# Inlining of the low-part split of u and the FFN residual add into the Vector and GpSimd step functions

A Trainium2 kernel in raw Bass, reviewed for correctness before it was run.

## The reference

~~~python
import numpy as np
import jax
import jax.numpy as jnp
def _softmax(x, axis=-1):
    return jax.nn.softmax(x, axis=axis)
def _gelu(x):
    return jax.nn.gelu(x, approximate=True)
def _silu(x):
    return jax.nn.silu(x)
def _sigmoid(x):
    return jax.nn.sigmoid(x)
def _layernorm(x, axis=-1, eps=1e-05):
    m = jnp.mean(x, axis=axis, keepdims=True)
    v = jnp.var(x, axis=axis, keepdims=True)
    return (x - m) / jnp.sqrt(v + eps)
def _scatter_add(tgt, idx, src, axis=0):
    return tgt.at[idx].add(src)
def _segment_sum(src, seg, n):
    return jax.ops.segment_sum(src, seg, n)
kernel_name = 'mk_decoder_postln_d1_seqx_r8_41d2c4'
def setup_inputs(seed: int=0):
    np.random.seed(seed)
    _w = jnp.asarray
    def _rec_inputs():
        import jax
        import jax.numpy as jnp
        _rk = jax.random.key(seed)
        x = -0.000125 + 0.9999 * jax.random.normal(jax.random.fold_in(_rk, 1), (32, 64, 512), jnp.float32)
        _lenS = 64 - jax.random.randint(jax.random.fold_in(_rk, 7), (32,), 0, max(1, 64 // 4) + 1, jnp.int32)
        _lenS2 = 64 - jax.random.randint(jax.random.fold_in(_rk, 8), (32,), 0, max(1, 64 // 4) + 1, jnp.int32)
        _ctx_4096P = jax.random.normal(jax.random.fold_in(_rk, 11), (32, 16, 512), jnp.float32)
        _ctx_4096c = jax.random.dirichlet(jax.random.fold_in(_rk, 511), 0.3 * jnp.ones((16,), jnp.float32), (32, 64))
        _ctx_4096t = jnp.einsum('bsk,bkd->bsd', _ctx_4096c, _ctx_4096P)
        _ctx_4096t = _ctx_4096t * jax.lax.rsqrt(jnp.mean(jnp.square(_ctx_4096t)) + 1e-12) * 0.953939
        ctx_4096 = -1.52775e-05 + 0.999936 * (_ctx_4096t + 0.3 * jax.random.normal(jax.random.fold_in(_rk, 611), (32, 64, 512), jnp.float32))
        return (x, ctx_4096)
    x, ctx_4096 = _rec_inputs()
    def _L0_attn_setup():
        import jax, jax.numpy as jnp
        import numpy as np
        NUM_Q_HEADS = 32
        NUM_KV_GROUPS = 8
        HEAD_SIZE = 128
        ROPE_THETA = 10000.0
        def _rope_cos_sin(T, dim, dtype=jnp.float32):
            freqs = 1.0 / ROPE_THETA ** (jnp.arange(0, dim, 2, dtype=jnp.float32) / dim)
            angle = jnp.arange(T, dtype=jnp.float32)[:, None] * freqs[None, :]
            return (jnp.cos(angle).astype(dtype), jnp.sin(angle).astype(dtype))
        def _apply_rope(x, cos, sin):
            xr = x[..., 0::2]
            xi = x[..., 1::2]
            or_ = xr * cos - xi * sin
            oi_ = xr * sin + xi * cos
            out = jnp.stack([or_, oi_], axis=-1)
            return out.reshape(x.shape)
        key = jax.random.key(seed)
        ks = jax.random.split(key, 5)
        B, T, C = (2, 128, 512)
        H, G, D = (NUM_Q_HEADS, NUM_KV_GROUPS, HEAD_SIZE)
        s = 1.0 / np.sqrt(C)
        return {'x': jax.random.normal(ks[0], (B, T, C), dtype=jnp.float32), 'Wq': jax.random.normal(ks[1], (C, H * D), dtype=jnp.float32) * s, 'Wk': jax.random.normal(ks[2], (C, G * D), dtype=jnp.float32) * s, 'Wv': jax.random.normal(ks[3], (C, G * D), dtype=jnp.float32) * s, 'Wo': jax.random.normal(ks[4], (H * D, C), dtype=jnp.float32) * (1.0 / np.sqrt(H * D)), 'bo': jnp.zeros((C,), dtype=jnp.float32)}
    _L0_attn_all = _L0_attn_setup()
    _L0_attn_in = {k: v for k, v in _L0_attn_all.items() if k in ('Wq', 'Wk', 'Wv', 'Wo', 'bo')}
    del _L0_attn_all
    def _L0_xattn_setup():
        import jax, jax.numpy as jnp
        import numpy as np
        NUM_HEADS = 8
        def _proj(W, b, x):
            return jnp.einsum('oi,bil->bol', W, x) + b[:, None]
        key = jax.random.key(seed)
        ks = jax.random.split(key, 11)
        B, D, L = (16, 64, 512)
        s = 1.0 / np.sqrt(D).astype(np.float32)
        return {'x_query': jax.random.normal(ks[0], (B, D, L), jnp.float32), 'x_key': jax.random.normal(ks[1], (B, D, L), jnp.float32), 'x_value': jax.random.normal(ks[2], (B, D, L), jnp.float32), 'Wq': jax.random.normal(ks[3], (D, D), jnp.float32) * s, 'bq': jax.random.normal(ks[4], (D,), jnp.float32) * 0.01, 'Wk': jax.random.normal(ks[5], (D, D), jnp.float32) * s, 'bk': jax.random.normal(ks[6], (D,), jnp.float32) * 0.01, 'Wv': jax.random.normal(ks[7], (D, D), jnp.float32) * s, 'bv': jax.random.normal(ks[8], (D,), jnp.float32) * 0.01, 'Wo': jax.random.normal(ks[9], (D, D), jnp.float32) * s, 'bo': jax.random.normal(ks[10], (D,), jnp.float32) * 0.01}
    _L0_xattn_all = _L0_xattn_setup()
    _L0_xattn_in = {k: v for k, v in _L0_xattn_all.items() if k in ('Wq', 'bq', 'Wk', 'bk', 'Wv', 'bv', 'Wo', 'bo')}
    del _L0_xattn_all
    def _L0_ffn_setup():
        import jax, jax.numpy as jnp
        import numpy as np
        @jax.custom_vjp
        def ste_sign(w):
            return jnp.sign(w)
        def _ste_fwd(w):
            return (jnp.sign(w), w)
        def _ste_bwd(w, g):
            mask = ((w > -1) & (w < 1)).astype(g.dtype)
            return (g * mask,)
        ste_sign.defvjp(_ste_fwd, _ste_bwd)
        key = jax.random.key(seed)
        k = jax.random.split(key, 6)
        B, S, H, O, E = (4, 256, 512, 512, 8)
        return {'x': jax.random.normal(k[0], (B, S, H), dtype=jnp.float32), 'weight': jax.random.normal(k[1], (O, H), dtype=jnp.float32) * 0.02, 'bias': jax.random.normal(k[2], (O,), dtype=jnp.float32) * 0.02, 'gate_w': jax.random.normal(k[3], (E, H), dtype=jnp.float32) * 0.02, 'in_channel_scale': jax.random.normal(k[4], (E, H), dtype=jnp.float32), 'out_channel_scale': jax.random.normal(k[5], (E, O), dtype=jnp.float32)}
    _L0_ffn_all = _L0_ffn_setup()
    _L0_ffn_in = {k: v for k, v in _L0_ffn_all.items() if k in ('weight', 'bias', 'gate_w', 'in_channel_scale', 'out_channel_scale')}
    del _L0_ffn_all
    return {'x': x, 'ctx_4096': ctx_4096, 'L0_attn_Wq': _L0_attn_in['Wq'], 'L0_attn_Wk': _L0_attn_in['Wk'], 'L0_attn_Wv': _L0_attn_in['Wv'], 'L0_attn_Wo': _L0_attn_in['Wo'], 'L0_attn_bo': _L0_attn_in['bo'], 'L0_xattn_Wq': _L0_xattn_in['Wq'], 'L0_xattn_bq': _L0_xattn_in['bq'], 'L0_xattn_Wk': _L0_xattn_in['Wk'], 'L0_xattn_bk': _L0_xattn_in['bk'], 'L0_xattn_Wv': _L0_xattn_in['Wv'], 'L0_xattn_bv': _L0_xattn_in['bv'], 'L0_xattn_Wo': _L0_xattn_in['Wo'], 'L0_xattn_bo': _L0_xattn_in['bo'], 'L0_ffn_weight': _L0_ffn_in['weight'], 'L0_ffn_bias': _L0_ffn_in['bias'], 'L0_ffn_gate_w': _L0_ffn_in['gate_w'], 'L0_ffn_in_channel_scale': _L0_ffn_in['in_channel_scale'], 'L0_ffn_out_channel_scale': _L0_ffn_in['out_channel_scale']}
def reference(x, ctx_4096, L0_attn_Wq, L0_attn_Wk, L0_attn_Wv, L0_attn_Wo, L0_attn_bo, L0_xattn_Wq, L0_xattn_bq, L0_xattn_Wk, L0_xattn_bk, L0_xattn_Wv, L0_xattn_bv, L0_xattn_Wo, L0_xattn_bo, L0_ffn_weight, L0_ffn_bias, L0_ffn_gate_w, L0_ffn_in_channel_scale, L0_ffn_out_channel_scale):
    import jax
    import jax.numpy as jnp
    def _L0_attn_ref(x, Wq, Wk, Wv, Wo, bo):
        import jax, jax.numpy as jnp
        import numpy as np
        NUM_Q_HEADS = 32
        NUM_KV_GROUPS = 8
        HEAD_SIZE = 128
        ROPE_THETA = 10000.0
        def _rope_cos_sin(T, dim, dtype=jnp.float32):
            freqs = 1.0 / ROPE_THETA ** (jnp.arange(0, dim, 2, dtype=jnp.float32) / dim)
            angle = jnp.arange(T, dtype=jnp.float32)[:, None] * freqs[None, :]
            return (jnp.cos(angle).astype(dtype), jnp.sin(angle).astype(dtype))
        def _apply_rope(x, cos, sin):
            xr = x[..., 0::2]
            xi = x[..., 1::2]
            or_ = xr * cos - xi * sin
            oi_ = xr * sin + xi * cos
            out = jnp.stack([or_, oi_], axis=-1)
            return out.reshape(x.shape)
        B, T, C = x.shape
        H, G, D = (NUM_Q_HEADS, NUM_KV_GROUPS, HEAD_SIZE)
        rep = H // G
        q = (x @ Wq).reshape(B, T, H, D).transpose(0, 2, 1, 3)
        k = (x @ Wk).reshape(B, T, G, D).transpose(0, 2, 1, 3)
        v = (x @ Wv).reshape(B, T, G, D).transpose(0, 2, 1, 3)
        cos, sin = _rope_cos_sin(T, D)
        q = _apply_rope(q, cos, sin)
        k = _apply_rope(k, cos, sin)
        qg = q.reshape(B, G, rep, T, D)
        scores = jnp.einsum('bgrtd,bgsd->bgrts', qg, k) * D ** (-0.5)
        causal = jnp.tril(jnp.ones((T, T), dtype=bool))
        scores = jnp.where(causal, scores, -jnp.inf)
        probs = jax.nn.softmax(scores, axis=-1)
        out = jnp.einsum('bgrts,bgsd->bgrtd', probs, v)
        out = out.reshape(B, H, T, D).transpose(0, 2, 1, 3).reshape(B, T, H * D)
        return out @ Wo + bo
    def _L0_xattn_ref(x_query, x_key, x_value, Wq, bq, Wk, bk, Wv, bv, Wo, bo):
        import jax, jax.numpy as jnp
        import numpy as np
        NUM_HEADS = 8
        def _proj(W, b, x):
            return jnp.einsum('oi,bil->bol', W, x) + b[:, None]
        B, D, L = x_query.shape
        h = NUM_HEADS
        Lh = L // h
        q = _proj(Wq, bq, x_query)
        k = _proj(Wk, bk, x_key)
        v = _proj(Wv, bv, x_value)
        qh = q.reshape(B, D, h, Lh).transpose(2, 0, 1, 3)
        kh = k.reshape(B, D, h, Lh).transpose(2, 0, 1, 3)
        vh = v.reshape(B, D, h, Lh).transpose(2, 0, 1, 3)
        scale = 1.0 / jnp.sqrt(jnp.asarray(Lh, x_query.dtype))
        scores = jnp.einsum('hbdk,hbek->hbde', qh, kh) * scale
        p = jax.nn.softmax(scores, axis=-1)
        xh = jnp.einsum('hbde,hbek->hbdk', p, vh)
        x = xh.transpose(1, 2, 0, 3).reshape(B, D, L)
        return _proj(Wo, bo, x)
    def _L0_ffn_ref(x, weight, bias, gate_w, in_channel_scale, out_channel_scale):
        import jax, jax.numpy as jnp
        import numpy as np
        @jax.custom_vjp
        def ste_sign(w):
            return jnp.sign(w)
        def _ste_fwd(w):
            return (jnp.sign(w), w)
        def _ste_bwd(w, g):
            mask = ((w > -1) & (w < 1)).astype(g.dtype)
            return (g * mask,)
        ste_sign.defvjp(_ste_fwd, _ste_bwd)
        B, S, H = x.shape
        xf = x.reshape(-1, H)
        router_logits = xf @ gate_w.T
        routing = jax.nn.softmax(router_logits.astype(jnp.float32), axis=1).astype(x.dtype)
        in_scale = routing @ in_channel_scale
        out_scale = routing @ out_channel_scale
        wb = ste_sign(weight)
        out = xf * in_scale @ wb.T * out_scale + bias
        return out.reshape(B, S, -1)
    x = _layernorm(x + _L0_attn_ref(x, L0_attn_Wq, L0_attn_Wk, L0_attn_Wv, L0_attn_Wo, L0_attn_bo), axis=-1)
    x = _layernorm(x + _L0_xattn_ref(x, ctx_4096, ctx_4096, L0_xattn_Wq, L0_xattn_bq, L0_xattn_Wk, L0_xattn_bk, L0_xattn_Wv, L0_xattn_bv, L0_xattn_Wo, L0_xattn_bo), axis=-1)
    x = _layernorm(x + _L0_ffn_ref(x, L0_ffn_weight, L0_ffn_bias, L0_ffn_gate_w, L0_ffn_in_channel_scale, L0_ffn_out_channel_scale), axis=-1)
    return x
_drawn_inputs = setup_inputs
def setup_inputs(seed=0):
    import zlib
    import numpy as np
    out = dict(_drawn_inputs(seed))
    spreads = {'L0_attn_bo': (0.0, 0.1)}
    factors = {'L0_xattn_bq': 23.243,
     'L0_xattn_bk': 21.416,
     'L0_xattn_bv': 43.519,
     'L0_xattn_bo': 64.0,
     'L0_ffn_bias': 8.0}
    for name, (base, spread) in spreads.items():
        noise = np.random.default_rng([zlib.crc32(name.encode()), seed]).standard_normal(out[name].shape)
        drawn = base * np.exp(spread * noise) if base else spread * noise
        out[name] = jnp.asarray(drawn.astype(out[name].dtype))
    for name, factor in factors.items():
        out[name] = (out[name] * factor).astype(out[name].dtype)
    return out
~~~

## The kernel before

This version passed the check below.

Parts that the change does not touch are left out, as marked.

~~~python
from contextlib import ExitStack
import concourse.bass as bass
import numpy as np
from concourse import mybir
ALU = mybir.AluOpType
ACT = mybir.ActivationFunctionType
AX_X = mybir.AxisListType.X
F32 = mybir.dt.float32
F32R = mybir.dt.float32r
P = 128
BANK = 512
B, T, C = 32, 64, 512
TOKENS = B * T
G, REP, D = 8, 4, 128
KT = C // P
CHUNK = 512
CHUNKS = TOKENS // CHUNK
PAIRS = CHUNK // P
TILES = TOKENS // P
GCOLS = (REP + 2) * D
XH, LH = 8, 64
E = 8
PART = 32
PARTS = 3 * PART
EPS = 1e-5
ATTN_SCALE = float(D) ** -0.5
CROSS_SCALE = float(LH) ** -0.5
MASKED = -1e38
PROJ_TILES = REP + 2
ROPE_TILES = REP + 1
COS, SIN, MASK, IDENT, CONSTS = 0, T, 2 * T, 3 * T, 3 * T + P
BANK_PROJ, BANK_SCORE, BANK_TURN, BANK_ACC = 0, 2, 4, 6
(BANK_K, BANK_DIAG, _, BANK_IN, BANK_V, BANK_OUT, BANK_X2, BANK_MIX,
 BANK_SIGN, BANK_LOGIT, BANK_Q, BANK_CROSS, BANK_XS, _, BANK_ROUTE) = (k % 8 for k in range(15))
def decoder_layer(nc, x, ctx, wqkv, wo, attn_bo, consts, x_wq, x_bq, x_wk, x_bk, x_wv, x_bv,
                  x_wo, x_bo, f_w, f_bias, f_gate, f_in, f_out, out):
    outer = ExitStack()
    with outer:
        def sem(name):
            return outer.enter_context(nc.semaphore(name))
        def sb(stack, name, shape, dt=F32):
            return stack.enter_context(nc.sbuf_tensor(name, shape, dt))
        ps = outer.enter_context(nc.psum_tensor("ps", [P, 8, BANK], F32))
# ... lines 44 to 78 left out
        x2 = sb(two, "x2", [P, 2, C])
        x2_biased = sb(two, "x2_biased", [P, 2, C])
        x2_turn = sb(two, "x2_turn", [P, 2, KT, P])
        xq_turn = sb(two, "xq_turn", [P, KT, P])
# ... lines 83 to 89 left out
        u = sb(two, "u", [P, KT, P])
        u_high = sb(two, "u_high", [P, KT, P], F32R)
        u_low = sb(two, "u_low", [P, KT, P], F32R)
        out_scale = sb(two, "out_scale", [P, C])
        xsum3 = sb(two, "xsum3", [P, 2, C])
        final = sb(two, "final", [P, 2, C])
        sign_w = sb(two, "sign_w", [P, KT, C], F32R)
# ... lines 97 to 138 left out
        scales_zeroed, scales_high, scales_ready = sem("scales_zeroed"), sem("scales_high"), sem("scales_ready")
        routed_high, routing_zeroed, constants_set = sem("routed_high"), sem("routing_zeroed"), sem("constants_set")
        norm_step = [sem(f"norm_step{k}") for k in (1, 2, 3)]
        var_done = [sem(f"var_done{k}") for k in (1, 2, 3)]
        offset_done = [sem(f"offset_done{k}") for k in (1, 2, 3)]
        rstd_done = [sem(f"rstd_done{k}") for k in (1, 2, 3)]
        x1_done, x1_copied, x2_done, x3_done = sem("x1_done"), sem("x1_copied"), sem("x2_done"), sem("x3_done")
        k_projected, v_projected, q_projected = sem("k_projected"), sem("v_projected"), sem("q_projected")
        k_copied, xv_copied, q_copied = sem("k_copied"), sem("xv_copied"), sem("q_copied")
        x_scored, x_max_done, x_shifted, x_exp_done = (
            sem("x_scored"), sem("x_max_done"), sem("x_shifted"), sem("x_exp_done"))
        x_sum_done, x_inv_done, x_normed = sem("x_sum_done"), sem("x_inv_done"), sem("x_normed")
        diag_turned, diag_copied = sem("diag_turned"), sem("diag_copied")
        x_mixed, mix_copied, cross_done, sum2_done = (
            sem("x_mixed"), sem("mix_copied"), sem("cross_done"), sem("sum2_done"))
        x2_biased_done, x2_turned, x2_copied = sem("x2_biased_done"), sem("x2_turned"), sem("x2_copied")
        logits_done, r_max_done, r_exp_done, r_inv_done, routed = (
            sem("logits_done"), sem("r_max_done"), sem("r_exp_done"), sem("r_inv_done"), sem("routed"))
        routing_turned, routing_copied = sem("routing_turned"), sem("routing_copied")
        in_scaled, u_done, u_high_done, u_low_done = (
            sem("in_scaled"), sem("u_done"), sem("u_high_done"), sem("u_low_done"))
        out_scale_ready, out_scale_copied = sem("out_scale_ready"), sem("out_scale_copied")
        signed_done, scaled_done, sum3_done, stored = (
            sem("signed_done"), sem("scaled_done"), sem("sum3_done"), [sem("stored0"), sem("stored1")])
        block = outer.enter_context(nc.Block())
        ALL = G * CHUNKS
        SMALL, BLOCKS, BIASES = 16 * 9, 16 * 8, 16 * 8
        def over_groups(eng, iteration, finish):
            for c in range(CHUNKS):
                iteration(c, 0, c, c == 0, False)
            with eng.Fori(1, G - 1) as g:
                for c in range(CHUNKS):
                    iteration(g * CHUNKS + c, g, c, False, False)
            for c in range(CHUNKS):
                iteration(ALL - CHUNKS + c, G - 1, c, False, True)
            finish(ALL)
        PEEL, TAIL = 8, 2
        def fixed_step(step, i):
            step(i, i % 2, *(0 <= i - k < TILES for k in range(-1, 6)))
        def over_tiles(eng, step, start=2):
            for i in range(start, PEEL):
                fixed_step(step, i)
            with eng.Fori(0, (TILES - TAIL - PEEL) // 2) as h:
                for odd in range(2):
                    step(h * 2 + (PEEL + odd), odd, True, True, True, True, True, True, True)
            for i in range(TILES - TAIL, TILES + 5):
                fixed_step(step, i)
        def split_u_low(eng, engine, t):
            eng.wait_ge(u_high_done, t + 1)
            engine.tensor_tensor(u_low[:, :, :], u[:, :, :], u_high[:, :, :].bitcast(F32), ALU.subtract)\
                .then_inc(u_low_done, 1)
        def add_residual(eng, engine, t, slot):
            eng.wait_ge(scaled_done, t + 1)
            eng.wait_ge(x2_biased_done, t + 1)
            engine.tensor_tensor(xsum3[:, slot, :], xsum3[:, slot, :], x2_biased[:, slot, :], ALU.add)\
                .then_inc(sum3_done, 1)
        def resid_tile(i):
            return resid[:, i, :] if isinstance(i, int) else \
                resid[:, :, :].rearrange("p i c -> p (i c)")[:, bass.ts(i, C)]
        def score_columns(b, j):
            return (b // 2) * 4 + 2 * j + b % 2
        @block.sync
        def _(sp):
            sp.dma_start(const[:, :], consts).then_inc(const_loaded, 16)
            xt = x.rearrange("(i p) c -> p i c", p=P)
            sp.dma_start(stage[:, :, 0:D], wqkv[0, :, :, 0:D]).then_inc(wk_loaded, 16)
            for c in range(CHUNKS):
                sp.dma_start(resid[:, c * PAIRS:(c + 1) * PAIRS, :],
                             xt[:, c * PAIRS:(c + 1) * PAIRS, :]).then_inc(x_loaded[c], 16)
                if c == 0:
                    sp.dma_start(stage[:, :, D:GCOLS], wqkv[0, :, :, D:GCOLS]).then_inc(wqkv_loaded, 16)
                    sp.dma_start(bo_row, attn_bo.partition_broadcast(P)).then_inc(bo_loaded, 16)
            def load_wo(g):
                sp.wait_ge(w_low_done, g + PROJ_TILES)
                sp.dma_start(stage_wo, wo[g]).then_inc(wo_loaded, 16)
            def load_wqkv(g):
                sp.wait_ge(wo_low_done, g)
                sp.dma_start(stage[:, :, :], wqkv[g]).then_inc(wqkv_loaded, 16)
            load_wo(0)
            load_wqkv(1)
            for k, bias in enumerate((x_bq, x_bk)):
                for b in range(2):
                    sp.dma_start(bias_rows[:, k, b * T:(b + 1) * T],
                                 bias.partition_broadcast(P)).then_inc(bias_loaded, 16)
            for k, bias in enumerate((x_bv, x_bo)):
                for b in range(2):
                    sp.dma_start(bias_cols[b * T:(b + 1) * T, k:k + 1],
                                 bias.rearrange("(p o) -> p o", o=1)).then_inc(bias_loaded, 16)
            sp.wait_ge(blocks_zeroed, 1)
            for k, w in enumerate((x_wq, x_wk, x_wv, x_wo)):
                for b in range(2):
                    sp.dma_start(blocks[b * T:(b + 1) * T, k, b * T:(b + 1) * T], w).then_inc(blocks_loaded, 16)
            load_wo(1)
            with sp.Fori(2, G) as g:
                load_wqkv(g)
                load_wo(g)
            ct = ctx.rearrange("(i p) c -> i p c", p=P)
            ot = out.rearrange("(i p) c -> i p c", p=P)
            def step(i, odd, n, a, b, c, d, e, f):
                if a:
                    if not isinstance(i, int) or i >= 2:
                        sp.wait_ge(v_projected, i - 1)
                    sp.dma_start(ctx_t[:, odd, :], ct[i] if isinstance(i, int) else
                                 ctx[bass.ts(i, P), :]).then_inc(ctx_loaded[odd], 16)
                if not isinstance(i, int) or i >= 6:
                    store(i - 6, odd)
            def store(t, slot):
                sp.wait_ge(x3_done, t + 1)
                sp.dma_start(ot[t] if isinstance(t, int) else out[bass.ts(t, P), :],
                             final[:, slot, :]).then_inc(stored[slot], 16)
            sp.wait_ge(projected, ALL * PROJ_TILES)
            fixed_step(step, 0)
# ... lines 251 to 263 left out
        def _(pe):
# ... lines 265 to 382 left out
            def project_xk(i, odd):
# ... lines 384 to 386 left out
                if looped or i >= 5:
                    pe.wait_ge(scaled_done, t4)
                elif i:
                    pe.wait_ge(k_copied, i)
# ... lines 391 to 397 left out
            def step(i, odd, n, a, b, c, d, e, f):
                looped = not isinstance(i, int)
                t0, t1, t2, t3, t4, t5 = i + 1, i - 1, i - 2, i - 3, i - 4, i - 5
                o1 = 1 - odd
                if a and (looped or i != 1):
                    project_xk(i, odd)
# ... lines 404 to 451 left out
                if d:
# ... lines 453 to 455 left out
                    for k in range(KT):
                        last = nc.tensor.transpose(ps[:, BANK_X2, k * P:(k + 1) * P],
                                                   x2[:, o1, k * P:(k + 1) * P], ident)
                    last.then_inc(x2_turned, 1)
                if a:
# ... lines 461 to 469 left out
                def sign_product():
                    pe.wait_ge(u_low_done, t4 + 1)
                    if a:
                        pe.wait_ge(k_copied, i + 1)
                    elif t4 >= 1:
                        pe.wait_ge(scaled_done, t4)
                    for k in range(KT):
                        mm(ps[:, BANK_SIGN, :], u_high[:, k, :], sign_w[:, k, :], start=(k == 0), stop=False)
                        last = mm(ps[:, BANK_SIGN, :], u_low[:, k, :], sign_w[:, k, :], start=False,
                                  stop=(k == KT - 1))
                    last.then_inc(signed_done, 1)
                def router_logits():
# ... lines 482 to 484 left out
                    for k in range(KT):
                        last = mm(ps[:, BANK_LOGIT, 0:E], x2_turn[:, o1, k, :], gate_w[:, k, :],
                                  start=(k == 0), stop=(k == KT - 1))
                    last.then_inc(logits_done, 1)
# ... lines 489 to 536 left out
        def _(act):
# ... lines 538 to 544 left out
            def swap(n, c, j):
                slot, bank = (c + j) % 2, BANK_PROJ + j % 2
                act.wait_ge(projected, PROJ_TILES * n + j + 1)
                if not isinstance(n, int) or ROPE_TILES * n + j >= 2:
                    act.wait_ge(rotated, ROPE_TILES * n + j - 1)
                copy(swapped[0:64, slot, :], ps[64:128, bank, :])
                copy(swapped[64:128, slot, :], ps[0:64, bank, :]).then_inc(swap_done, 1)
            def exponential(m):
                for h in range(2):
# ... lines 554 to 577 left out
            def step(i, odd, n, a, b, c, d, e, f):
                looped = not isinstance(i, int)
                t0, t1, t2, t3, t4, t5 = i + 1, i - 1, i - 2, i - 3, i - 4, i - 5
                o1 = 1 - odd
                if e:
                    act.wait_ge(routing_turned, t4 + 1)
# ... lines 584 to 604 left out
                if e:
                    act.wait_ge(u_done, t4 + 1)
                    if looped or t4 >= 1:
                        act.wait_ge(signed_done, t4)
                    copy(u_high[:, :, :], u[:, :, :]).then_inc(u_high_done, 1)
                    act.wait_ge(out_scale_ready, t4 + 1)
                    if looped or t4 >= 1:
                        act.wait_ge(scaled_done, t4)
                    copy(out_scale[:, :], ps[:, BANK_OUT, :]).then_inc(out_scale_copied, 1)
                if c:
# ... lines 615 to 618 left out
                if d:
                    act.wait_ge(x2_turned, t3 + 1)
                    if looped or t3 >= 2:
                        act.wait_ge(u_done, t3 - 1)
                    copy(x2_turn[:, o1, :, :], ps[:, BANK_X2, :].rearrange("p (k t) -> p k t", k=KT))\
                        .then_inc(x2_copied, 1)
                if a:
# ... lines 626 to 638 left out
                if f:
                    if looped or t5 >= 2:
                        act.wait_ge(stored[o1], (i - 6 + odd) * 8 if looped else 16 * (t5 // 2))
                    act.wait_ge(offset_done[2], t5 + 1)
                    apply_norm(2, final[:, o1, :], xsum3[:, o1, :], x3_done)
                if n:
                    apply_norm(0, resid_tile(t0), resid_tile(t0), x1_done)
# ... lines 646 to 698 left out
        def _(dve):
            v = nc.vector
            v.memset(v_low[:, :, :, :].bitcast(F32), 0.0).then_inc(zeroed, 1)
            def low(dst, src, high):
                return v.tensor_tensor(dst, src, high, ALU.subtract)
            def split_w_high(g, n):
                dve.wait_ge(wqkv_loaded, 16 * g + 16)
# ... lines 706 to 713 left out
            def split_x_low(c):
                for t in range(c * PAIRS, (c + 1) * PAIRS):
                    dve.wait_ge(x_high_done, t + 1)
                    hi = x_high[:, :, t * P:(t + 1) * P]
                    low(x_low[:, :, t * P:(t + 1) * P],
                        ps[:, 2 + t % 6, :].rearrange("p (k t) -> p k t", k=KT),
                        hi.bitcast(F32)).then_inc(x_low_done, 1)
            def add_bias(c):
# ... lines 722 to 724 left out
                for t in range(c * PAIRS, (c + 1) * PAIRS):
                    v.tensor_tensor(resid[:, t, :], resid[:, t, :], bo_row, ALU.add).then_inc(biased, 1)
            def split_first_w_high(j):
                cols = slice(j * D, (j + 1) * D)
# ... lines 729 to 736 left out
            def times_cos(n, c, j):
                slot, bank = (c + j) % 2, BANK_PROJ + j % 2
                dve.wait_ge(swap_done, ROPE_TILES * n + j + 1)
                if not isinstance(n, int) or ROPE_TILES * n + j >= 2:
                    dve.wait_ge(rotated, ROPE_TILES * n + j - 1)
                v.tensor_tensor(by_cos[:, slot, :].rearrange("p (b t) -> p b t", t=T),
                                ps[:, bank, :].rearrange("p (b t) -> p b t", t=T),
                                cos.unsqueeze(1).to_broadcast([P, 8, T]), ALU.mult).then_inc(cos_done, 1)
            def shift(m):
                for h in range(2):
# ... lines 747 to 749 left out
                    v.tensor_tensor(prob[:, 8 * h:8 * h + 8, :],
                                    ps[:, BANK_SCORE + h, :].rearrange("p (a s) -> p a s", s=T),
                                    causal.unsqueeze(1).to_broadcast([P, 8, T]), ALU.add).then_inc(masked, 1)
                for h in range(2):
                    seg = slice(8 * h, 8 * h + 8)
                    dve.wait_ge(masked, 2 * m + h + 1)
                    v.tensor_reduce(row_max[:, seg], prob[:, seg, :], AX_X, ALU.max).then_inc(max_done, 1)
                for h in range(2):
                    seg = slice(8 * h, 8 * h + 8)
                    dve.wait_ge(max_done, 2 * m + h + 1)
                    v.tensor_tensor(prob[:, seg, :], prob[:, seg, :],
                                    row_max[:, seg].unsqueeze(2).to_broadcast([P, 8, T]),
                                    ALU.subtract).then_inc(shifted, 1)
            def sums(m):
                for h in range(2):
                    seg = slice(8 * h, 8 * h + 8)
                    dve.wait_ge(exp_done, 2 * m + h + 1)
                    v.tensor_reduce(row_sum[:, seg], prob[:, seg, :], AX_X, ALU.add).then_inc(sum_done, 1)
                for h in range(2):
                    seg = slice(8 * h, 8 * h + 8)
# ... lines 770 to 778 left out
            def turn_low(m):
                for h in range(2):
                    dve.wait_ge(pt_high_done, 2 * m + h + 1)
                    for b in range(2):
                        rows, others = slice(b * T, (b + 1) * T), slice((1 - b) * T, (2 - b) * T)
                        last = low(pt[others, 2 * h:2 * h + 2, b, :],
                                   ps[rows, BANK_TURN + h, :].rearrange("p (q j) -> p q j", q=2),
                                   pt[rows, 2 * h:2 * h + 2, b, :].bitcast(F32))
                    last.then_inc(pt_low_done, 1)
            def mixed_low(m, r):
                bank = (BANK_ACC, BANK_ACC + 1, BANK_TURN, BANK_TURN + 1)[r]
                dve.wait_ge(o_high_done, 4 * m + r + 1)
                perm = "p h (b t) -> p b h t"
                low(o_low[:, r % 2, :, :].rearrange(perm, b=2),
                    ps[:, bank, :].rearrange("p (b h t) -> p b h t", b=2, h=REP),
                    o_high[:, r % 2, :, :].bitcast(F32).rearrange(perm, b=2)).then_inc(o_low_done, 1)
            def add(m, c, r):
                dve.wait_ge(out_projected, 4 * m + r + 1)
                tile = resid[:, c * PAIRS + r, :]
                v.tensor_tensor(tile, ps[:, BANK_ACC + r % 2, :], tile, ALU.add).then_inc(resid_added, 1)
            def stats_of(k, t, src):
                v.bn_stats(stats[:, k, :], src).then_inc(norm_step[k], 1)
            def stats_landed(k, t):
                dve.wait_ge(norm_step[k], 2 * t + 1)
                if not isinstance(t, int) or t >= 1:
                    dve.wait_ge(rstd_done[k], t)
                    if k != 1:
                        dve.wait_ge(offset_done[k], t)
            def moments_of(k):
                v.bn_aggr(moments[:, k, :], stats[:, k, :]).then_inc(norm_step[k], 1)
            def step(i, odd, n, a, b, c, d, e, f):
                looped = not isinstance(i, int)
                t0, t1, t2, t3, t4, t5 = i + 1, i - 1, i - 2, i - 3, i - 4, i - 5
                o1 = 1 - odd
                if a:
                    dve.wait_ge(k_projected, i + 1)
                    if looped or i >= 1:
                        dve.wait_ge(x_scored, i)
                    v.tensor_tensor(xk_turn[:, :, :], ps[:, BANK_K, :].rearrange("p (k q) -> p k q", k=KT),
                                    bias_rows[:, 1:2, :].to_broadcast([P, KT, P]), ALU.add).then_inc(k_copied, 1)
                if d:
                    if looped or t3 >= 2:
                        dve.wait_ge(x2_turned, t3 - 1)
                        dve.wait_ge(x2_biased_done, t3 - 1)
                    dve.wait_ge(rstd_done[1], t3 + 1)
                    v.tensor_scalar(x2[:, o1, :], xsum2[:, :], moments[:, 1, 0:1], rstd[:, 1:2],
                                    ALU.subtract, ALU.mult).then_inc(x2_done, 1)
                if e:
                    dve.wait_ge(in_scaled, t4 + 1)
                    if looped or t4 >= 1:
                        dve.wait_ge(u_low_done, t4)
                    v.tensor_tensor(u[:, :, :], ps[:, BANK_IN, :].rearrange("p (k t) -> p k t", k=KT),
                                    x2_turn[:, odd, :, :], ALU.mult).then_inc(u_done, 1)
                if f and not a:
                    add_residual(dve, v, t5, o1)
                if e and not a:
                    split_u_low(dve, v, t4)
                if b:
                    dve.wait_ge(x_exp_done, t1 + 1)
                    v.tensor_reduce(x_sum[:, :], xprob[:, :, :], AX_X, ALU.add).then_inc(x_sum_done, 1)
                    dve.wait_ge(x_sum_done, t1 + 1)
                    v.reciprocal(x_inv[:, :], x_sum[:, :]).then_inc(x_inv_done, 1)
                if n:
                    stats_of(0, t0, resid_tile(t0))
                if f:
                    dve.wait_ge(sum3_done, t5 + 1)
                    stats_of(2, t5, xsum3[:, o1, :])
                if n:
                    stats_landed(0, t0)
                if f:
                    stats_landed(2, t5)
                if a:
                    dve.wait_ge(q_projected, i + 1)
                    v.tensor_tensor(xq_turn[:, :, :], ps[:, BANK_Q, :].rearrange("p (k q) -> p k q", k=KT),
                                    bias_rows[:, 0:1, :].to_broadcast([P, KT, P]), ALU.add).then_inc(q_copied, 1)
                if n:
                    moments_of(0)
                if f:
                    moments_of(2)
                def scale_out():
                    dve.wait_ge(signed_done, t4 + 1)
                    dve.wait_ge(out_scale_copied, t4 + 1)
                    if looped or t4 >= 2:
                        dve.wait_ge(x3_done, t4 - 1)
                    v.tensor_tensor(xsum3[:, odd, :], ps[:, BANK_SIGN, :], out_scale[:, :], ALU.mult)\
                        .then_inc(scaled_done, 1)
                if e and c:
                    scale_out()
                if d:
                    dve.wait_ge(logits_done, t3 + 1)
                    v.tensor_reduce(r_max[:, :], ps[:, BANK_LOGIT, 0:E], AX_X, ALU.max, negate=True)\
                        .then_inc(r_max_done, 1)
                if d:
                    dve.wait_ge(r_exp_done, t3 + 1)
                    v.reciprocal(r_inv[:, :], r_sum[:, :]).then_inc(r_inv_done, 1)
                    dve.wait_ge(r_inv_done, t3 + 1)
                    if looped or t3 >= 1:
                        dve.wait_ge(routing_turned, t3)
                    high = routing[:, 0:2 * PART].rearrange("p (a e) -> p a e", a=2)[:, :, 0:E]
                    v.tensor_scalar(high, r_exp[:, :].unsqueeze(1).to_broadcast([P, 2, E]), r_inv[:, 0:1], None,
                                    ALU.mult).then_inc(routed_high, 1)
                    dve.wait_ge(routed_high, t3 + 1)
                    v.scalar_tensor_tensor(routing[:, 2 * PART:2 * PART + E], r_exp[:, :], r_inv[:, 0:1],
                                           routing[:, 0:E].bitcast(F32), ALU.mult, ALU.subtract).then_inc(routed, 1)
                if e and not c:
                    scale_out()
                if c:
                    dve.wait_ge(cross_done, t2 + 1)
                    v.scalar_tensor_tensor(xsum2[:, :], ps[:, BANK_CROSS, :], bias_cols[:, 1:2], resid_tile(t2),
                                           ALU.add, ALU.add).then_inc(sum2_done, 1)
                if c:
                    dve.wait_ge(sum2_done, t2 + 1)
# ... lines 891 to 893 left out
                if a:
# ... lines 895 to 901 left out
                    for hh in range(2):
                        seg = slice(4 * hh, 4 * hh + 4)
                        last = v.tensor_tensor(
                            xprob[:, seg, :],
                            ps[:, BANK_XS + hh, 0:KT * LH].rearrange("p (h e) -> p h e", e=LH),
                            x_max[:, seg].unsqueeze(2).to_broadcast([P, 4, LH]), ALU.subtract)
                    last.then_inc(x_shifted, 1)
                if c:
                    moments_of(1)
            def sign_tile(k):
# ... lines 912 to 915 left out
                dve.wait_ge(sign_step, 3 * k + 2)
                v.tensor_tensor(sign_w[:, k, :], raw_w[:, k, :], below[:, :], ALU.subtract).then_inc(sign_step, 1)
            def iteration(n, g, c, first, last_group):
                m, mc = n - 1, (c - 1) % CHUNKS
# ... lines 920 to 944 left out
                for b in range(2):
                    rows = slice(b * T, (b + 1) * T)
                    last = low(v_low[rows, :, b, :], ps[rows, BANK_PROJ, :].rearrange("p (r d) -> p r d", r=PAIRS),
                               v_high[rows, :, b, :].bitcast(F32))
                last.then_inc(v_low_done, 1)
# ... lines 950 to 953 left out
                if not first:
                    if first_group:
                        dve.wait_ge(biased, n * PAIRS)
                    add(m, mc, 0)
                    mixed_low(m, 2)
                    if c == CHUNKS - 1 and not last_group:
                        split_w_high(g + 1, n + 1)
                    add(m, mc, 1)
                    mixed_low(m, 3)
                    if last_chunk:
# ... lines 964 to 966 left out
                        fixed_step(step, 0)
                    add(m, mc, 2)
                    if last_chunk:
                        dve.wait_ge(small_loaded, SMALL)
                        sign_tile(0)
                    add(m, mc, 3)
                if first_group:
                    if c:
# ... lines 975 to 980 left out
            def finish(n):
# ... lines 982 to 985 left out
                sign_tile(1)
                add(m, CHUNKS - 1, 0)
                mixed_low(m, 2)
                sign_tile(2)
                add(m, CHUNKS - 1, 1)
                mixed_low(m, 3)
                fixed_step(step, 1)
                add(m, CHUNKS - 1, 2)
                add(m, CHUNKS - 1, 3)
                dve.wait_ge(resid_added, 4 * ALL)
                fixed_step(step, 2)
# ... lines 997 to 1001 left out
        def _(pool):
            gp = nc.gpsimd
            def split_w_low(g):
                pool.wait_ge(w_high_done, g + PROJ_TILES)
                gp.tensor_tensor(w_low[:, :, :], stage[:, :, :], w_high[:, :, :].bitcast(F32),
                                 ALU.subtract).then_inc(w_low_done, 1)
            def split_wo_low(g):
                pool.wait_ge(wo_high_done, g + 1)
                gp.tensor_tensor(wo_low[:, :, :], stage_wo, wo_high[:, :, :].bitcast(F32),
                                 ALU.subtract).then_inc(wo_low_done, 1)
            def rotate(n, c, j, first):
                slot = (c + j) % 2
                pool.wait_ge(swap_done, ROPE_TILES * n + j + 1)
                part = swapped[:, slot, :].rearrange("p (b t) -> p b t", t=T)
                gp.tensor_tensor(part, part, sin.unsqueeze(1).to_broadcast([P, 8, T]), ALU.mult)\
                    .then_inc(sin_done, 1)
                pool.wait_ge(sin_done, ROPE_TILES * n + j + 1)
                pool.wait_ge(cos_done, ROPE_TILES * n + j + 1)
                if j == 0 and not first:
                    pool.wait_ge(scored, 2 * n)
                dst = k_rot[:, :].rearrange("p (b t) -> p b t", t=T) if j == 0 else \
                    q_rot[:, (j - 1) // 2, :, (j - 1) % 2, :]
                gp.tensor_tensor(dst, by_cos[:, slot, :].rearrange("p (b t) -> p b t", t=T), part,
                                 ALU.add).then_inc(rotated, 1)
            for j in range(PROJ_TILES):
                cols = slice(j * D, (j + 1) * D)
                pool.wait_ge(w_high_done, j + 1)
                gp.tensor_tensor(w_low[:, :, cols], stage[:, :, cols], w_high[:, :, cols].bitcast(F32),
                                 ALU.subtract).then_inc(w_low_done, 1)
            def iteration(n, g, c, first, last_group):
                rotate(n, c, 0, first)
                for j in range(1, ROPE_TILES):
                    rotate(n, c, j, first)
                if c == CHUNKS - 1 and not last_group:
                    split_w_low(g + 1)
                if c == 0:
                    split_wo_low(g)
            over_groups(pool, iteration, lambda n: None)
            pool.wait_ge(projected, ALL * PROJ_TILES)
            gp.memset(scales_raw[:, :, :], 0.0).then_inc(scales_zeroed, 1)
            for k, value in enumerate((EPS, -0.5, -1.0)):
                gp.memset(norm_const[:, k:k + 1], value).then_inc(constants_set, 1)
            gp.memset(routing[:, :].bitcast(F32), 0.0).then_inc(routing_zeroed, 1)
            gp.memset(xdiag[:, :, :], 0.0).then_inc(diag_zeroed, 1)
            pool.wait_ge(constants_set, 3)
            pool.wait_ge(diag_zeroed, 1)
            def power(k, t, used):
                one = slice(k, k + 1)
                pool.wait_ge(norm_step[k], 2 * t + 2)
                if not isinstance(t, int) or t >= 1:
                    pool.wait_ge(used, t)
                gp.tensor_tensor(var_eps[:, one], moments[:, k, 1:2], norm_const[:, 0:1], ALU.add)\
                    .then_inc(var_done[k], 1)
                if k != 1:
                    gp.tensor_tensor(minus_mean[:, one], moments[:, k, 0:1], norm_const[:, 2:3], ALU.mult)\
                        .then_inc(var_done[k], 1)
                pool.wait_ge(var_done[k], (1 if k == 1 else 2) * (t + 1))
                gp.tensor_tensor(rstd[:, one], var_eps[:, one], norm_const[:, 1:2], ALU.pow)\
                    .then_inc(rstd_done[k], 1)
                if k != 1:
                    pool.wait_ge(rstd_done[k], t + 1)
                    gp.tensor_tensor(offset[:, one], minus_mean[:, one], rstd[:, one], ALU.mult)\
                        .then_inc(offset_done[k], 1)
            def step(i, odd, n, a, b, c, d, e, f):
                looped = not isinstance(i, int)
                t0, t1, t2, t3, t4, t5 = i + 1, i - 1, i - 2, i - 3, i - 4, i - 5
                o1 = 1 - odd
                if f and a:
                    add_residual(pool, gp, t5, o1)
                if e and a:
                    split_u_low(pool, gp, t4)
                if b:
                    pool.wait_ge(x_inv_done, t1 + 1)
                    if looped or t1 >= 1:
                        pool.wait_ge(diag_turned, 2 * t1)
                    for bb in range(2):
                        rows = slice(bb * T, (bb + 1) * T)
                        gp.tensor_tensor(xdiag[rows, :, bb * T:(bb + 1) * T], xprob[rows, :, :],
                                         x_inv[rows, :].unsqueeze(2).to_broadcast([T, XH, LH]), ALU.mult)\
                            .then_inc(x_normed, 1)
                        pool.wait_ge(x_normed, 2 * t1 + bb + 1)
                if n:
                    power(0, t0, x1_done)
                if f:
                    power(2, t5, x3_done)
                if not looped and i == 3:
                    pool.wait_ge(small_loaded, SMALL)
                if d:
                    pool.wait_ge(x2_done, t3 + 1)
                    if looped or t3 >= 2:
                        pool.wait_ge(sum3_done, t3 - 1)
                    gp.tensor_tensor(x2_biased[:, o1, :], x2[:, o1, :], fbias_row[:, :], ALU.add)\
                        .then_inc(x2_biased_done, 1)
                if c:
                    power(1, t2, x2_done)
            fixed_step(step, -1)
            fixed_step(step, 0)
            pool.wait_ge(scales_high, 1)
            rows = slice(PART, PART + E)
            gp.tensor_tensor(scales[rows, :, :], scales_raw[rows, :, :], scales[rows, :, :].bitcast(F32),
                             ALU.subtract).then_inc(scales_ready, 1)
            pool.wait_ge(scales_ready, 1)
            fixed_step(step, 1)
            over_tiles(pool, step)
def _shape_constants():
    freqs = (1.0 / np.float32(10000.0) ** (np.arange(0, D, 2, dtype=np.float32) / D)).astype(np.float32)
    angle = np.arange(T, dtype=np.float32)[None, :] * freqs[:, None]
    cos, sin = np.cos(angle).astype(np.float32), np.sin(angle).astype(np.float32)
    table = np.zeros((P, CONSTS), np.float32)
    table[:, COS:COS + T] = np.concatenate([cos, cos])
    table[:, SIN:SIN + T] = np.concatenate([-sin, sin])
    late = np.arange(T)[None, :] > (np.arange(P) % T)[:, None]
    table[:, MASK:MASK + T] = np.where(late, np.float32(MASKED), np.float32(0))
    table[:, IDENT:IDENT + P] = np.eye(P, dtype=np.float32)
    return table
def _halves(w, heads):
    return w.reshape(C, heads, D // 2, 2).transpose(0, 1, 3, 2).reshape(C, heads, D)
def kernel(**inputs):
# ... lines 1120 to 1138 left out
    args = [nc.dram_tensor(k, v.shape, mybir.dt.from_np(v.dtype), kind="ExternalInput").ap()
            for k, v in arrays.items()]
    args.append(nc.dram_tensor("out", (TOKENS, C), F32, kind="ExternalOutput").ap())
# ... lines 1142 to 1145 left out
~~~

## The change

The two helpers shared by the Vector and GpSimd programs, `split_u_low` and `add_residual`, are removed, and their bodies are written out where they were called. GpSimd still does this work while the pipeline has new tiles entering (`a` true), and Vector takes it over in the drain (`not a`). On the Vector side the split uses that engine's existing `low` helper. The schedule, semaphores and arithmetic are meant to stay as they were.

~~~diff
--- before.py
+++ after.py
@@ -182,17 +182,8 @@
                 for odd in range(2):
                     step(h * 2 + (PEEL + odd), odd, True, True, True, True, True, True, True)
             for i in range(TILES - TAIL, TILES + 5):
                 fixed_step(step, i)
-        def split_u_low(eng, engine, t):
-            eng.wait_ge(u_high_done, t + 1)
-            engine.tensor_tensor(u_low[:, :, :], u[:, :, :], u_high[:, :, :].bitcast(F32), ALU.subtract)\
-                .then_inc(u_low_done, 1)
-        def add_residual(eng, engine, t, slot):
-            eng.wait_ge(scaled_done, t + 1)
-            eng.wait_ge(x2_biased_done, t + 1)
-            engine.tensor_tensor(xsum3[:, slot, :], xsum3[:, slot, :], x2_biased[:, slot, :], ALU.add)\
-                .then_inc(sum3_done, 1)
         def resid_tile(i):
             return resid[:, i, :] if isinstance(i, int) else \
                 resid[:, :, :].rearrange("p i c -> p (i c)")[:, bass.ts(i, C)]
         def score_columns(b, j):
@@ -829,11 +820,15 @@
                         dve.wait_ge(u_low_done, t4)
                     v.tensor_tensor(u[:, :, :], ps[:, BANK_IN, :].rearrange("p (k t) -> p k t", k=KT),
                                     x2_turn[:, odd, :, :], ALU.mult).then_inc(u_done, 1)
                 if f and not a:
-                    add_residual(dve, v, t5, o1)
+                    dve.wait_ge(scaled_done, t5 + 1)
+                    dve.wait_ge(x2_biased_done, t5 + 1)
+                    v.tensor_tensor(xsum3[:, o1, :], xsum3[:, o1, :], x2_biased[:, o1, :], ALU.add)\
+                        .then_inc(sum3_done, 1)
                 if e and not a:
-                    split_u_low(dve, v, t4)
+                    dve.wait_ge(u_high_done, t4 + 1)
+                    low(u_low[:, :, :], u[:, :, :], u_high[:, :, :].bitcast(F32)).then_inc(u_low_done, 1)
                 if b:
                     dve.wait_ge(x_exp_done, t1 + 1)
                     v.tensor_reduce(x_sum[:, :], xprob[:, :, :], AX_X, ALU.add).then_inc(x_sum_done, 1)
                     dve.wait_ge(x_sum_done, t1 + 1)
@@ -1066,11 +1061,16 @@
                 looped = not isinstance(i, int)
                 t0, t1, t2, t3, t4, t5 = i + 1, i - 1, i - 2, i - 3, i - 4, i - 5
                 o1 = 1 - odd
                 if f and a:
-                    add_residual(pool, gp, t5, o1)
+                    pool.wait_ge(scaled_done, t5 + 1)
+                    pool.wait_ge(x2_biased_done, t5 + 1)
+                    gp.tensor_tensor(xsum3[:, o1, :], xsum3[:, o1, :], x2_biased[:, o1, :], ALU.add)\
+                        .then_inc(sum3_done, 1)
                 if e and a:
-                    split_u_low(pool, gp, t4)
+                    pool.wait_ge(u_high_done, t4 + 1)
+                    gp.tensor_tensor(u_low[:, :, :], u[:, :, :], u_high[:, :, :].bitcast(F32),
+                                     ALU.subtract).then_inc(u_low_done, 1)
                 if b:
                     pool.wait_ge(x_inv_done, t1 + 1)
                     if looped or t1 >= 1:
                         pool.wait_ge(diag_turned, 2 * t1)
~~~

## The check

The check is the build for the chip, then a run in the instruction-level simulator with its race detector on. The run must end, and the outputs must be finite and agree with the reference within bounds. The ways it can end:

A. it passes
B. a data race: two accesses to the same memory (SBUF, PSUM or DRAM) that nothing orders, a PSUM bank conflict among them
C. a semaphore race: a wait that different increments can meet, or an increment or clear that is not ordered with a wait and can change what the wait sees
D. deadlock or hang: instructions wait on each other for ever, whether the build finds the cycle, the simulator stops, or the run times out
E. NaN or inf turns up in an output or on the way
F. wrong values: finite, but they differ from the reference by more than the check allows
G. a read of memory that was never written or still holds another tile's data, or an access out of bounds
H. the build refuses the kernel: no space, an operand or instruction that the hardware rules do not allow, or a check of the builder such as low-precision accumulation
I. the chip stops the program with an error

## The review, before the run

The change replaces four calls with four bodies, so the main question is whether each engine's instruction stream stays the same.

**Names and scope.** The old helpers took `(eng, engine, t)`, and `add_residual` also took `slot`.
- The Vector calls were `add_residual(dve, v, t5, o1)` and `split_u_low(dve, v, t4)`. The new text waits on `dve`, issues on `v`, and uses `t5`, `o1` and `t4`.
- The GpSimd calls were `(pool, gp, t5, o1)` and `(pool, gp, t4)`, and the new text matches them.
- `low(dst, src, high)` returns `v.tensor_tensor(dst, src, high, ALU.subtract)`, so `.then_inc(u_low_done, 1)` lands on the same instruction. The visible part of `step` binds `high` but never `low`, so the closure resolves.

**Leftover callers.** A call in an elided line would raise a NameError at build. With TILES = 16, `e` holds for i = 4..19 and `f` for i = 5..20.
- Split: GpSimd at i = 4..15 (12), Vector at i = 16..19 (4), 16 in total.
- Residual: GpSimd at i = 5..15 (11), Vector at i = 16..20 (5), 16 in total.

The four visible sites cover every tile, so a fifth caller would have overcounted `u_low_done` or `sum3_done` in the version that passed.

**Loop form.** `over_tiles` runs 2..7 fixed, then three trips of two steps (8..13), then 14..20. `a`, `e` and `f` are Python booleans, all true in the loop, so the loop emits only the GpSimd bodies. Bounds such as `t5 + 1` are the same loop expressions as before.

**u, u_high, u_low.**
- Vector writes `u` after `dve.wait_ge(u_low_done, t4)`, so the previous split has read it.
- ScalarE rewrites `u_high` after `act.wait_ge(signed_done, t4)`. TensorE's product had itself waited on `u_low_done`, so the previous split had finished reading `u_high`.
- The new split waits on `u_high_done, t4 + 1`. That count implies both the new `u` and the end of the previous product, so overwriting `u_low` is safe.

**xsum3 and x2_biased.** `scale_out` writes slot `odd` for t4. The next step adds in slot `o1`, which is the same physical slot. The add waits on `scaled_done` and `x2_biased_done`, both at t5 + 1. GpSimd rewrites `x2_biased` only after `sum3_done, t3 - 1`. All of these waits survive.

**Handover between engines.** This place deserves the least trust, because two engines increment one semaphore.
- For `u_low_done`, Vector at i = 16 waits for 12 before writing `u`, so all 12 GpSimd increments have landed before it adds the 13th.
- For `sum3_done`, Vector at i = 15 waits for `t5 + 1 = 11` before its statistics, so all 11 GpSimd increments precede its own.

No wait can be met by a different set of increments.

**Deadlock.** At i = 16 GpSimd's `x2_biased` for tile 13 needs `sum3_done` at 12. Vector supplies that with its add for tile 11, which needs only `x2_biased_done` at 12, produced at i = 14. The Vector order is still `u`, residual add, split, then reductions. The GpSimd order is still add, split, diagonal, norms. No cycle appears.

**Operand rules.** The four operations read and write SBUF only, so the PSUM skill page's ban on GpSimd access is respected. Inputs start at partition 0, so no cross-quadrant pair arises. `u_low` stays F32R and `u_high` is still read through `.bitcast(F32)`, so rounding is unchanged. No buffer, bank or initialisation moves.

Each suspicion ends at a line that emits the same instruction in the same position as the version that passed. What remains is a caller hidden in the elided text, which the counts exclude.

Chances: A 97%, B 0.5%, C 0.5%, D 0.5%, E 0.2%, F 0.4%, G 0.2%, H 0.6%, I 0.1%.

Forecast: A.

## The result

The version passed the check.

## Which parts matter

Each of these was run through the same check:

- the change without its part at lines 186 to 194 (from `def split_u_low(eng, engine, t):`) of the kernel before: passed the check

## Why

The version passes because all four replaced calls expand to the instruction they issued before, at the same position in the same engine's stream. The old helper issued `engine.tensor_tensor(..., ALU.subtract)` or `ALU.add` after its waits. The new text spells out those waits and that instruction with `dve`/`v` or `pool`/`gp`, and keeps `t4`, `t5` and `o1`.

**The `low` helper.** On Vector the split now goes through `low`, which is `return v.tensor_tensor(dst, src, high, ALU.subtract)`. The operand order is therefore still `u` minus `u_high`, and `.then_inc(u_low_done, 1)` still attaches to the subtract. Swapping `src` and `high` would have flipped the sign of the low part and shifted the sign product. A local named `low` assigned inside `step` would have hidden the helper and could have stopped the build.

**Removed names.** The helpers were shared by two engine programs, so one forgotten caller would have raised a NameError at build. The passing run shows there is none that the build reaches. The run that kept the definitions at lines 186 to 194 and changed only the call sites also passed. With the pass of the full change, it shows that keeping or dropping the definitions makes no difference to the check once the sites are rewritten. It says nothing more about the four bodies.

**Reuse of `u_low`.** Its reader is `sign_product`. ScalarE copies `u_high` for tile t4 only after `act.wait_ge(signed_done, t4)`, and the split waits for `u_high_done` at t4 + 1. That wait implies the earlier product has finished with `u_low`. Had it been written with `t4`, it would already be met by the previous tile's copy. The split could then read `u_high` while ScalarE writes it.

**Reuse of `xsum3` and `x2_biased`.** `scale_out` writes slot `odd` in one step, and the add uses `o1` in the next, which is the same slot. The waits for `scaled_done` and `x2_biased_done` at t5 + 1 order the add behind both producers. GpSimd rewrites `x2_biased` after `sum3_done, t3 - 1`, by which time tile t3 - 2 has been added. Writing `odd` for `o1` in one copy would have added into the slot of the newer tile.

**Handover between engines.** With 16 tiles, GpSimd splits at i = 4 to 15 and Vector at i = 16 to 19. At i = 16 Vector waits for `u_low_done` at 12 before writing `u`, so GpSimd's 12 increments precede Vector's first. GpSimd adds at i = 5 to 15 and Vector at i = 16 to 20. At i = 15 Vector waits for `sum3_done` at 11 before its statistics. Later waits count increments of both engines, but GpSimd's all come first, so each wait is met by one fixed set of increments. Leaving `and not a` or `and a` off one site would have counted a tile twice.

**What is not settled.** The two passing runs do not test any of the slips above; those outcomes are not run and rest on reading the code. Nor do they isolate one call site from the others.

## On a chip

The race detector's pass and the unchanged waits cover ordering between engines in the simulator, but no chip run is shown. The SBUF page of the Trainium skill says a GpSimd instruction that reads SBUF and a Vector instruction with two SBUF inputs can block each other on the shared port. Steps in which both engines work may therefore wait for that port, before the change as after it, while the semaphore waits traced above still order those accesses.

## The review in hindsight

The forecast of A was right. The step that decided it was comparing each call's arguments with the text that replaced it, including that `low` returns the Vector subtract so the increment lands on it. The review then counted the tiles per engine, 12 + 4 splits and 11 + 5 adds.

The count also did the work on leftover callers: a fifth site would have overcounted `u_low_done` or `sum3_done` in the earlier passing version. That was an inference about lines not visible to it, and the clean build agrees with it. The point about `low` not being rebound covered only the visible part of `step`, and the review said so. One step was loose: the deadlock paragraph says the add for tile 11 needs only `x2_biased_done` at 12, but it also waits for `scaled_done` at 12. Vector's own `scale_out` at i = 15 gives that count, so the conclusion stands.

## What to carry to other kernels

When a shared helper is written out at its call sites, check each copy against the helper for engine handle, tile index, slot, operand order and the instruction that carries the increment. Then check that no caller of the removed name remains, and that a substituted helper returns the instruction being incremented. Where one engine takes over another's increments of one semaphore, as here, count each engine's tiles and find the wait that puts one engine's last increment before the other's first.
